# A change to a kernel

A Trainium2 kernel in Tile. Each change is traced through the code before it is run; then its result is given, and at the end why.

## The inputs

From the reference program:

~~~python
kernel_name = 'mk_conv_seq_d2_conv_nhwc512_17ea09'
~~~

The reference program's inputs, by name, type and shape:

~~~text
x: float32 [8, 32, 32, 512]
L0_conv_gn_scale: float32 [512]
L0_conv_gn_bias: float32 [512]
L0_conv_w_qkv: float32 [512, 1536]
L0_conv_b_qkv: float32 [1536]
L0_conv_w_out: float32 [512, 512]
L0_conv_b_out: float32 [512]
L1_conv_ln_g: float32 [512]
L1_conv_ln_b: float32 [512]
L1_conv_wq: float32 [512, 512]
L1_conv_bq: float32 [512]
L1_conv_wv: float32 [512, 512]
L1_conv_bv: float32 [512]
L1_conv_dw_w: float32 [512, 1, 7, 7]
L1_conv_dw_b: float32 [512]
L1_conv_pw_w: float32 [2, 512, 1, 1]
L1_conv_mq_w: float32 [512, 512]
L1_conv_mq_b: float32 [512]
L1_conv_mk_w: float32 [512, 512]
L1_conv_mk_b: float32 [512]
L1_conv_mv_w: float32 [512, 512]
L1_conv_mv_b: float32 [512]
L1_conv_mo_w: float32 [512, 512]
L1_conv_mo_b: float32 [512]
L1_conv_mlp_w: float32 [512, 512]
L1_conv_mlp_b: float32 [512]
~~~

## The kernel

This version passes the check below. Parts that the changes do not touch are left out, as marked.

~~~python
from contextlib import ExitStack
import concourse.bass as bass
import concourse.tile as tile
from concourse import mybir
from concourse.bass import ds, ts
from concourse.masks import make_identity
from concourse._compat import with_exitstack
F32 = mybir.dt.float32
I32 = mybir.dt.int32
AF = mybir.ActivationFunctionType
ALU = mybir.AluOpType
AX = mybir.AxisListType
PSUM = bass.MemoryType.PSUM
DRAM = bass.MemoryType.DRAM
P = 128
B = 8
H = W = 32
S = H * W
C = 512
NC = C // P
NT = S // P
QB = 512
NQB = S // QB
NQT = QB // P
NH = 8
HD = 64
NHP = NH // 2
GRP = 16
G = 16
NS = G * G
KS = 7
SQ = 32
NSQ = P // SQ
PADS = 2
EARLY = 6
PADW = W + 6
PADH = H + 5
class InOrder:
    class Engine:
        def __init__(self, tc, engine):
            self.tc, self.engine = tc, engine
        def __getattr__(self, name):
            op = getattr(self.engine, name)
            def issue(*args, **kwargs):
                return self.tc.keep_in_program_order(op(*args, **kwargs))
            return issue
    def __init__(self, tc):
        self.nc = tc.nc
        for name in ("tensor", "vector", "scalar", "gpsimd", "sync"):
            setattr(self, name, InOrder.Engine(tc, getattr(tc.nc, name)))
    def __getattr__(self, name):
        return getattr(self.nc, name)
class Attention:
    @staticmethod
    def by_blocks(keys):
        return keys.rearrange("p (j q s) -> p s j q", s=NSQ, q=SQ)
    def __init__(self, nc, ident, ps_mm, ps_sc, ps_av, work, dram=None):
        self.nc, self.ident, self.work, self.dram = nc, ident, work, dram
        self.ps_mm, self.ps_sc, self.ps_av = ps_mm, ps_sc, ps_av
        self.av = self.sums = None
    def scores(self, u):
        nc, n = self.nc, u["tiles"]
        nk = 2 * QB // n
        if u["at"] == 0:
            self.sums = self.work.tile([P, NQT, 2], F32, tag="sums", name="sums", bufs=3)
        u["sums"] = self.sums
        sc = [self.ps_sc.tile([P, 2 * QB], F32, tag="sc", name="sc") for _ in range(2)]
# ... lines 68 to 79 left out
        nmax = [self.work.tile([P, NQT], F32, tag="nmax", name="nmax", bufs=6) for _ in range(2)]
# ... lines 81 to 85 left out
        for h in range(2):
            e = self.work.tile([P, 2 * QB], F32, tag="e", name="e", bufs=2)
# ... lines 88 to 94 left out
    def moved(self, u, h):
        nc, shape = self.nc, [P, NSQ, NS // P, NQT, SQ]
        sq = self.work.tile(shape, F32, tag="sq", name="sq", bufs=2)
        nc.vector.transpose(
            sq.rearrange("p s j i q -> p i (s j) q"),
            u["e"][h].rearrange("p (i b q) -> p i b q", i=NQT, q=SQ),
        )
        there = self.dram.tile([P, NSQ, NS // P * QB // NSQ], F32, tag="sq_d", name="sq_d", bufs=4)
        nc.sync.dma_start(there, sq.rearrange("p s j i q -> p s (j i q)"))
        u["et", h] = self.work.tile(shape, F32, tag="et", name="et", bufs=2)
        nc.sync.dma_start(
            u["et", h].rearrange("p r j i q -> p r (j i q)"),
            there.rearrange("(r k) s x -> (k s) r x", r=NSQ),
        )
    def product(self, u):
        self.av = self.ps_av.tile([P, QB], F32, tag="av", name="av")
        av = self.av.rearrange("p (i r q) -> p r i q", i=NQT, q=SQ)
        nkt = NS // P
        for j in range(nkt):
            for h in range(2):
                self.nc.tensor.matmul(
                    av[ds(h * HD, HD)],
                    lhsT=u["v"](j, h),
                    rhs=u["et", h][:, :, j],
                    start=(j == 0),
                    stop=(j == nkt - 1),
                )
    def share(self, sums):
        nc = self.nc
        rs = self.work.tile([P, NQT, 2], F32, tag="rs2", name="rs2", bufs=2)
        nc.vector.reciprocal(rs, sums)
        self.rep = self.work.tile([P, QB], F32, tag="rep", name="rep", bufs=1)
        nc.vector.tensor_copy(
            self.rep.rearrange("p (n d) -> p n d", d=HD),
            rs.rearrange("p i h -> p (i h)").unsqueeze(2).to_broadcast([P, 2 * NQT, HD]),
        )
    def turn(self):
        nc = self.nc
        ps = self.ps_mm.tile([P, QB], F32, tag="mm", name="mm")
        for i in range(NQT):
            nc.tensor.transpose(ps[:, ts(i, P)], self.rep[:, ts(i, P)], self.ident)
        self.inv = self.work.tile([P, QB], F32, tag="inv", name="inv", bufs=1)
        nc.scalar.copy(self.inv, ps)
    def scale(self, out):
        self.nc.vector.tensor_tensor(out, self.av, self.inv, ALU.mult)
class MovedAttention(Attention):
    def push(self, before, after, **u):
# ... lines 142 to 144 left out
        if n == 0:
            self.sq = self.work.tile([P, 2, NSQ, NT, 2, SQ], F32, tag="sq", name="sq")
# ... lines 147 to 154 left out
    def moved(self):
        et = self.work.tile([P, 2, NSQ, NT, 2, SQ], F32, tag="et", name="et")
        for s in range(NSQ):
            for r in range(NSQ):
                self.nc.sync.dma_start(
                    et[ds(s, SQ, NSQ), :, r].rearrange("p h j n q -> p h (j n q)"),
                    self.sq[ts(r, SQ), :, s].rearrange("p h j n q -> p h (j n q)"),
                )
        return et
    def part(self, et, v, half, first):
        if half == 0 and first:
            self.av = self.ps_av.tile([P, QB], F32, tag="av", name="av")
# ... lines 167 to 207 left out
):
# ... lines 209 to 211 left out
    const = ctx.enter_context(tc.tile_pool(name="const", bufs=1))
    dram = ctx.enter_context(tc.tile_pool(name="dram", bufs=1, space=DRAM))
    ps_mm = ctx.enter_context(tc.tile_pool(name="ps_mm", bufs=3, space=PSUM))
    ps_sc = ctx.enter_context(tc.tile_pool(name="ps_sc", bufs=2, space=PSUM))
    ps_av = ctx.enter_context(tc.tile_pool(name="ps_av", bufs=1, space=PSUM))
    ident = const.tile([P, P], F32, tag="ident", name="ident")
    make_identity(nc, ident)
    minus_half = const.tile([P, NC], F32, tag="minus_half", name="minus_half")
    nc.gpsimd.memset(minus_half, -0.5)
    mid = [dram.tile([S, C], F32, tag=f"mid{b}", name=f"mid{b}") for b in range(B)]
    hat_d = [dram.tile([P, NT, C], F32, tag=f"hat{b}", name=f"hat_d{b}") for b in range(B)]
    def mm_tile():
        return ps_mm.tile([P, QB], F32, tag="mm", name="mm")
    def by_chunk(w):
        return w.rearrange("(c p) o -> p c o", p=P)
    def load_w(pool, w, name):
        t = pool.tile([P, NC, w.shape[1]], F32, tag=name, name=name)
        nc.sync.dma_start(t, by_chunk(w))
        return t
    def load_cols(pool, v, name):
        t = pool.tile([P, v.shape[0] // P], F32, tag=name, name=name)
        with nc.allow_non_contiguous_dma(reason="a vector onto partitions"):
            nc.sync.dma_start(t, v.rearrange("(c p) -> p c", p=P))
        return t
    def load_row(pool, v, name):
        t = pool.tile([P, C], F32, tag=name, name=name)
        nc.sync.dma_start(t, v.partition_broadcast(P))
        return t
    def add_cols(dst, w, vec, on_scalar=False):
        n = dst.shape[1]
        ps = mm_tile()
# ... lines 243 to 257 left out
    def add_row(pool, dst, w, vec):
        rep = pool.tile([P, NC, P], F32, tag="rep", name="rep_w", bufs=1)
        nc.vector.tensor_copy(rep, vec.unsqueeze(2).to_broadcast([P, NC, P]))
        ps = mm_tile()
        for c in range(NC):
            nc.tensor.matmul(
                ps, lhsT=rep[:, c, :], rhs=w[:, c, :], start=(c == 0), stop=(c == NC - 1)
            )
        nc.vector.tensor_tensor(dst, ps, dst, ALU.add)
    def rstd(dst, var, eps):
        nc.vector.tensor_scalar(dst, var, eps, None, ALU.add)
        nc.gpsimd.tensor_tensor(dst, dst, minus_half[:, 0 : dst.shape[1]], ALU.pow)
    def project(lhsT, rhs):
        ps = mm_tile()
        out = ps[:, 0 : rhs(0).shape[-1]]
        for c in range(NC):
            nc.tensor.matmul(out, lhsT=lhsT(c), rhs=rhs(c), start=(c == 0), stop=(c == NC - 1))
        return out
    due = []
    def at(place, step):
        due.append((place, len(due), step))
    def run_due(until):
        now = sorted(x for x in due if x[0] < until)
        due[:] = [x for x in due if x[0] >= until]
        for x in now:
            x[2]()
    o_d = [dram.tile([P, NC, NS], F32, tag=f"o{b}", name=f"o_d{b}") for b in range(B)]
    def conv_pad(pad, ps, bq_row, half):
        nc.vector.tensor_tensor(
            pad[:, ds(3 + half * (H // 2), H // 2), ds(3, W)],
            ps.rearrange("p (i j) -> p i j", j=W),
            bq_row.rearrange("p (i j) -> p i j", j=W),
            ALU.add,
        )
    def conv_tap(acc, pad, dww, cb, i, first, part=None):
        u, v = divmod(i, KS)
        tap = dww[:, cb, i : i + 1]
        src = pad[:, ds(u, G, 2), ds(v, G, 2)]
        acc = acc.rearrange("p (i j) -> p i j", j=G)
        if part is not None:
            to = acc if first else part.rearrange("p (i j) -> p i j", j=G)
            nc.scalar.activation(to, src, AF.Copy, scale=tap)
            if not first:
                nc.gpsimd.tensor_tensor(acc, to, acc, ALU.add)
        elif first:
            nc.vector.tensor_scalar(acc, src, tap, None, ALU.mult)
        else:
            nc.vector.scalar_tensor_tensor(acc, src, tap, acc, ALU.mult, ALU.add)
    with ExitStack() as l0:
        wp = l0.enter_context(tc.tile_pool(name="w0", bufs=1))
        work = l0.enter_context(tc.tile_pool(name="work0", bufs=2))
        nc = InOrder(tc)
        NX = 2
        NX_T = 3
        xs = {}
        def load_x(b, t):
            if b < B:
                xs[b, t] = work.tile([P, C], F32, tag="x", name="x", bufs=NX)
                nc.gpsimd.dma_start(xs[b, t], x_tok[b][ts(t, P), :])
        x2 = work.tile([P, NC, QB], F32, tag="xT", name="x2", bufs=NX_T)
        for t in range(NQT):
            xs[0, t] = work.tile([P, C], F32, tag="attT", name="x0", bufs=NQB * NHP)
# ... lines 320 to 322 left out
        wqkv = wp.tile([P, NC, 3 * C], F32, tag="wqkv", name="wqkv")
# ... lines 324 to 330 left out
        def load_weight(w):
            room_w["w"] = work.tile([P, NC, C], F32, tag="w", name="w", bufs=1)
            nc.gpsimd.dma_start(room_w["w"], by_chunk(w))
# ... lines 334 to 337 left out
        gmat = wp.tile([P, P], F32, tag="gmat", name="gmat")
# ... lines 339 to 349 left out
        att = MovedAttention(nc, ident, ps_mm, ps_sc, ps_av, work)
        xTs, qkv = {}, {}
        def norm_steps(b, start, places):
            room = {}
            def turn(t):
                blk, i = divmod(t, NQT)
                if i == 0:
                    xTs[b, blk] = work.tile([P, NC, QB], F32, tag="xT", name="xT", bufs=NX_T)
                if t == 0:
                    room["stats"] = work.tile([P, NC, NT // 2, 6], F32, tag="stats", name="stats", bufs=1)
# ... lines 360 to 367 left out
            def two_tiles(i):
                blk, half = divmod(i, NQT // 2)
                for c in range(NC):
                    nc.vector.bn_stats(
                        room["stats"][:, c, i, :], xTs[b, blk][:, c, ts(half, 2 * P)]
                    )
            def gather():
                mv = room["mv"] = work.tile([P, NC, 2], F32, tag="mv", name="mv")
                stats = room["stats"]
                for c in range(NC):
                    nc.vector.bn_aggr(mv[:, c, :], stats[:, c, :, :].rearrange("p s f -> p (s f)"))
            def means():
                mv = room["mv"]
                ps = mm_tile()
                nc.tensor.matmul(ps[:, 0:NC], lhsT=gmat, rhs=mv[:, :, 0], start=True, stop=True)
                mu = room["mu"] = work.tile([P, NC], F32, tag="mu", name="mu")
                nc.vector.tensor_copy(mu, ps[:, 0:NC])
                dev = room["dev"] = work.tile([P, NC], F32, tag="dev", name="dev")
                nc.vector.tensor_tensor(dev, mv[:, :, 0], mu, ALU.subtract)
                nc.vector.tensor_tensor(dev, dev, dev, ALU.mult)
                nc.vector.tensor_tensor(dev, dev, mv[:, :, 1], ALU.add)
            def deviations():
                ps = mm_tile()
                nc.tensor.matmul(ps[:, 0:NC], lhsT=gmat, rhs=room["dev"], start=True, stop=True)
                room["rs"] = work.tile([P, NC], F32, tag="rs", name="rs")
                rstd(room["rs"], ps[:, 0:NC], 1e-6)
                nc.vector.tensor_tensor(room["rs"], room["rs"], gsc, ALU.mult)
                room["add"] = work.tile([P, NC], F32, tag="nadd", name="nadd")
                nc.vector.tensor_tensor(room["add"], room["mu"], room["rs"], ALU.mult)
                nc.vector.tensor_tensor(room["add"], gbi, room["add"], ALU.subtract)
# ... lines 398 to 418 left out
        def qkv_steps(b, hp, places):
            room = qkv[b, hp] = {}
            def rows(name, w0, bias, blk):
                if name == "q":
                    out = room[name, blk] = work.tile([P, QB], F32, tag=name, name=name, bufs=3)
                elif blk == 0:
                    room[name] = work.tile([P, S], F32, tag=name, name=name)
                xT = xTs[b, blk]
                ps = project(lambda c: wqkv[:, c, ds(w0, P)], lambda c: xT[:, c, :])
                if name == "k":
                    out = room[name].rearrange("p (s j q) -> p s j q", s=NSQ, q=SQ)
                    out, ps = out[:, :, ts(blk, NQT), :], att.by_blocks(ps)
                scale = 1.0 if name == "k" else 1.0 / HD
                nc.scalar.activation(out, ps, AF.Identity, bias=bias, scale=scale)
            def values(t0):
                v = work.tile([P, NQT, P], F32, tag="v", name="v", bufs=3)
# ... lines 435 to 458 left out
        def out_steps(b, attT, places, last=False):
# ... lines 460 to 463 left out
            def row(name, t):
                k = (t if name == "xr" else NT + t) // NQT
                if not last or k >= NX_T:
                    return work.tile([P, C], F32, tag="xr", name=name, bufs=5)
                if k not in rows:
                    rows[k] = work.tile([P, NC, QB], F32, tag="xT", name="rows", bufs=NX_T)
                return rows[k][:, t % NQT, :]
            def fetch(t):
                room[t] = row("xr", t)
                nc.gpsimd.dma_start(room[t], src[:, t, :])
            def add(t):
                nc.gpsimd.tensor_tensor(room[t], room[t], bout, ALU.add)
            def out(t):
                room["ps", t] = project(
                    lambda c: attT[c, t // NQT][:, ts(t % NQT, P)], lambda c: room_w["w"][:, c, :]
                )
            def summed(t):
                xr = room[t]
                nc.vector.tensor_tensor(xr, room["ps", t], xr, ALU.add)
                to_mid.dma_start(dst[:, t, :], xr)
                stats = work.tile([P, 6], F32, tag="stats1", name="stats1", bufs=2)
                mv = room["mv", t] = work.tile([P, 3], F32, tag="mv1", name="mv1", bufs=3)
                nc.vector.bn_stats(stats, xr)
                nc.vector.bn_aggr(mv[:, 0:2], stats)
                rstd(mv[:, 2:3], mv[:, 1:2], 1e-5)
            def norm(t):
                xr, mv = room[t], room["mv", t]
                hat = row("hat", t)
                nc.vector.tensor_scalar(
                    hat, xr, mv[:, 0:1], mv[:, 2:3], ALU.subtract, ALU.mult
                )
                nc.gpsimd.tensor_tensor(hat, hat, lng_row, ALU.mult)
                nc.gpsimd.tensor_tensor(hat, hat, lnb_row, ALU.add)
                to_hat.dma_start(hat_d[b][:, t, :], hat)
            for t in range(NT):
                for place, what in zip(places[t], (fetch, add, out, summed, norm)):
                    at(place, lambda t=t, what=what: what(t))
        def attention_out(attT, hp, qt, n, et, sums, room):
            blk, t = divmod(qt, NQT)
            half = t // 2
            at(n + 0.02, lambda: att.part(et, room["v"], half, True))
            at(n + 1.02, lambda: att.part(et, room["v"], half, False))
            if half == 0:
                return
            def scale():
                t = attT[hp, blk] = work.tile([P, QB], F32, tag="attT", name="attT", bufs=NQB * NHP)
                att.scale(t)
            at(n + 0.9, lambda: att.share(sums))
            at(n + 1.04, att.turn)
            at(n + 1.85, scale)
        def last_places(n, t):
            place = n + (1.1 if t < NQT else 4) + 0.05 * t
            ready = n - 3.5 + 0.1 * t if t < 6 else place - 0.2
            added = ready + 1.3 if t < 6 else place - 0.07
            return ready, added, place, place + 0.001, place + 0.0775
        conv = {}
        def conv_prep():
            conv["bq"] = wp.tile([P, C], F32, tag="bq_x", name="bq_x")
            nc.gpsimd.dma_start(conv["bq"], bq.partition_broadcast(P))
            conv["dww"] = wp.tile([P, NC, KS * KS], F32, tag="dww_x", name="dww_x")
            nc.gpsimd.dma_start(conv["dww"], dw_w.rearrange("(c p) a u v -> p c (a u v)", p=P))
            conv["pad"] = wp.tile([P, PADH, PADW], F32, tag="pad_x", name="pad_x")
            nc.gpsimd.memset(conv["pad"], 0.0)
            conv["part"] = wp.tile([P, 2, NS], F32, tag="part_x", name="part_x")
        def conv_chunk(b, cb, n):
            room = {}
            def operand():
                room["hat"] = work.tile([P, NT, P], F32, tag="hat_x", name="hat_x", bufs=1)
                nc.sync.dma_start(room["hat"], hat_d[b][:, :, ts(cb, P)])
            def fill(par):
                room["ps", par] = project(
                    lambda c: room["hat"][:, par * NC + c, :], lambda c: room_w["w"][:, c, :]
                )
            def fill_end(par):
                conv_pad(conv["pad"], room["ps", par], conv["bq"], par)
            def tap(i, name, part):
                first = name not in room
                if first:
                    room[name] = work.tile([P, NS], F32, tag=name, name=name, bufs=2 if part else 1)
                conv_tap(
                    room[name], conv["pad"], conv["dww"], cb, i, first,
                    conv["part"][:, i % 2, :] if part else None,
                )
            def joined():
                nc.gpsimd.tensor_tensor(room["oa"], room["od"], room["oa"], ALU.add)
                nc.gpsimd.dma_start(o_d[b][:, cb, :], room["oa"])
            loaded, starts, counts, end = conv_plan[cb]
            at(n + loaded, operand)
            for par, place in enumerate(starts):
                at(n + place, lambda par=par: fill(par))
                at(n + int(place) + 0.85 + 0.03 * par, lambda par=par: fill_end(par))
            i = 0
            for unit, by_scalar, by_vector in counts:
                early = by_scalar if unit == end else by_scalar // 2
                for k in range(by_scalar):
                    place = 0.05 + 0.01 * k if k < early else 0.9 + 0.01 * k
                    at(n + unit + place, lambda i=i: tap(i, "oa", True))
                    i += 1
                for k in range(by_vector):
                    place = 0.86 + 0.01 * k if unit != end else 0.1 + 0.01 * k
                    at(n + unit + place, lambda i=i: tap(i, "od", False))
                    i += 1
            assert i == KS * KS
            at(n + end + 0.84, joined)
        conv_plan = [
            (20.5, (24.3, 25.3),
# ... lines 570 to 577 left out
        ]
        per = NHP * NT
        first_places = [
            (-1, -1, 1.3, -1, 0.3, 2.3),
# ... lines 582 to 603 left out
        for b in range(B):
            first = b * per
            for hp in range(1, NHP):
                places = first_places if b == 0 else pair_places
                qkv_steps(b, hp, [first + p for p in places[hp]])
            if b + 1 < B:
                norm_steps(b + 1, first, norm_places)
                qkv_steps(b + 1, 0, [first + per + p for p in pair_places[0]])
            if b > 0:
                chunks = [(b - 2, cb) for cb in range(2, NC)] + [(b - 1, cb) for cb in range(2)]
                if b == 1:
                    at(first + 15.6, lambda: load_weight(wq))
                else:
                    for place, w in ((0.95, w_out), (7.6, wq), (9.95, w_out), (15.6, wq)):
                        at(first + place, lambda w=w: load_weight(w))
                for i, cb in chunks:
                    if 0 <= i < EARLY:
                        conv_chunk(i, cb, first - per * (b - 1 - i))
                if b + 1 == B:
                    at(first + 17.9, lambda: load_weight(w_out))
            for hp in range(NHP):
                for qt in range(NT):
                    n = first + hp * NT + qt
                    if n % per == 0 and b > 0:
                        last, attT = attT, {}
                        out_steps(
                            b - 1, last,
                            [[n + p - 2.4, n + p - 1.4, n + p, int(n + p) + 0.85, n + p + 1.55]
                             for p in out_places],
                        )
                    t = qkv[b, hp]
                    et = att.push(
                        before=lambda n=n: run_due(n + 0.8),
                        after=lambda n=n: run_due(n + 1),
                        tiles=1,
                        at=qt % NQT,
                        q=t["q", qt // NQT][:, ts(qt % NQT, P)],
                        k=t["k"],
                    )
                    if et is not None:
                        attention_out(attT, hp, qt, n + 3, et, att.sums, t)
        out_steps(B - 1, attT, [last_places(B * per, t) for t in range(NT)], last=True)
        run_due(B * per + 100)
    with ExitStack() as l1:
        nc = tc.nc
        def pool(name, bufs=1):
            return l1.enter_context(tc.tile_pool(name=name, bufs=bufs, reuse_waits="tile"))
        first, raw, late, late2, cv, cvhat, wp = (
            pool(n) for n in ("first", "raw", "late", "late2", "cv", "cvhat", "w2")
        )
        work = pool("work1", 2)
        nc = InOrder(tc)
        wq_r = load_w(first, wq, "wq_r")
        wvk = wp.tile([P, NC, C], F32, tag="wvk", name="wvk")
        wvv = wp.tile([P, NC, C], F32, tag="wvv", name="wvv")
        wqq = wp.tile([P, NC, C], F32, tag="wqq", name="wqq")
        bqq, bvk, bvv, bv_c, bq_c, lng, lnb = (
            wp.tile([P, NC], F32, tag=n, name=n)
            for n in ("bqq", "bvk", "bvv", "bv_c", "bq_c", "lng", "lnb")
        )
        dwb = cv.tile([P, NC], F32, tag="dwb", name="dwb")
        dww = cv.tile([P, NC, KS * KS], F32, tag="dww", name="dww")
        pww = cv.tile([P, NC, 2], F32, tag="pww", name="pww")
        def load_small():
            with nc.allow_non_contiguous_dma(reason="small vectors onto partitions"):
                for t, v in (
                    (bvk, mk_b), (bv_c, bv), (bvv, mv_b), (bqq, mq_b), (bq_c, bq), (lng, ln_g),
                    (lnb, ln_b),
                ):
                    nc.sync.dma_start(t, v.rearrange("(c p) -> p c", p=P))
        def load_conv():
            with nc.allow_non_contiguous_dma(reason="small vectors onto partitions"):
                nc.sync.dma_start(dwb, dw_b.rearrange("(c p) -> p c", p=P))
                nc.sync.dma_start(dww, dw_w.rearrange("(c p) a u v -> p c (a u v)", p=P))
                for o in range(2):
                    nc.sync.dma_start(
                        pww[:, :, o], pw_w[o].rearrange("(c p) a b -> p (c a b)", p=P)
                    )
        refs = cv.tile([P, 2, 2], F32, tag="refs", name="refs")
        pid = cv.tile([P, 1], I32, tag="pid", name="pid")
        rc = cv.tile([P, 2], I32, tag="rc", name="rc")
        nc.gpsimd.iota(pid, pattern=[[0, 1]], base=0, channel_multiplier=1)
        nc.vector.tensor_scalar(rc[:, 0:1], pid, 4, None, ALU.logical_shift_right)
        nc.vector.tensor_scalar(rc[:, 1:2], pid, G - 1, None, ALU.bitwise_and)
        for h in range(2):
            nc.vector.tensor_copy(refs[:, h, :], rc)
        nc.vector.tensor_scalar(refs[:, 1, 0:1], refs[:, 1, 0:1], float(P // G), None, ALU.add)
        nc.vector.tensor_scalar(refs, refs, 0.5, 2.0 / G, ALU.add, ALU.mult)
        nc.vector.tensor_scalar(refs, refs, -1.0, None, ALU.add)
        pads = [cv.tile([P, PADH, PADW], F32, tag=f"pad{i}", name=f"pad{i}") for i in range(PADS)]
        for pad in pads:
            nc.gpsimd.memset(pad, 0.0)
        att = Attention(nc, ident, ps_mm, ps_sc, ps_av, work, dram)
        smps = {}
        def prep():
            wT = [work.tile([P, NC, C], F32, tag="attH", name="wT") for _ in range(2)]
            raws = {}
            def fetch(w, name):
                raws[name] = raw.tile([P, NC, C], F32, tag="hat", name="raw", bufs=2)
                nc.sync.dma_start(raws[name], by_chunk(w))
            def turn(w, k, m):
                ps = mm_tile()
                for c in range(NC):
                    nc.tensor.transpose(ps[:, ts(c, P)], w[:, c, ts(m, P)], ident)
                nc.scalar.copy(wT[k][:, m, :], ps)
            def product(dst, k, raw, i):
                ps = project(lambda m: wT[k][:, m, ts(i, P)], lambda m: raw[:, m, :])
                nc.scalar.copy(dst[:, i, :], ps)
            fetch(wv, "wv")
            fetch(mk_w, "mk")
            load_small()
            for m in range(NC):
                turn(wq_r, 0, m)
            for m in range(NC):
                turn(raws["wv"], 1, m)
            fetch(mv_w, "mv")
            for name, k, dst, bias, b_in in (
                ("mk", 1, wvk, bvk, bv_c), ("mv", 1, wvv, bvv, bv_c), ("mq", 0, wqq, bqq, bq_c)
            ):
                for i in range(NC):
                    product(dst, k, raws[name], i)
                    if name == "mq" and i == 0:
                        points(0)
                add_cols(bias, raws[name], b_in, on_scalar=True)
                if name == "mk":
                    fetch(mq_w, "mq")
                if name == "mv":
                    load_late()
        chat, room = {}, {}
        def conv_fetch(b, cb):
            chat[b, cb] = cvhat.tile([P, NT, P], F32, tag="hat", name="hat", bufs=2)
            nc.sync.dma_start(chat[b, cb], hat_d[b][:, :, ts(cb, P)])
        def conv_load(b):
            room[b, "o"] = cv.tile([P, NC, NS], F32, tag="o", name="o")
            nc.sync.dma_start(room[b, "o"], o_d[b][:, :, :])
        def fill(b, cb, par):
            hat = chat[b, cb]
            room["ps"] = project(lambda c: hat[:, par * NC + c, :], lambda c: wq_r[:, c, :])
        def fill_end(cb, par):
            conv_pad(pads[cb % PADS], room["ps"], bq_row, par)
        def tap(b, cb, i):
            if i == 0:
                room["chunk"] = cv.tile([P, NS], F32, tag="chunk", name="chunk", bufs=2)
            conv_tap(room["chunk"], pads[cb % PADS], dww, cb, i, i == 0)
            if i == KS * KS - 1:
                nc.gpsimd.dma_start(o_d[b][:, cb, :], room["chunk"])
        def conv_gelu(b):
            o = room[b, "o"]
            for cb in range(NC):
                nc.scalar.activation(o[:, cb, :], o[:, cb, :], AF.Gelu, bias=dwb[:, cb : cb + 1])
        def offsets(b):
            o = room[b, "o"]
            ps = mm_tile()
            for h in range(2):
                for cb in range(NC):
                    nc.tensor.matmul(
                        ps[:, ts(h, 2)], lhsT=o[:, cb, ts(h, P)], rhs=pww[:, cb, :],
                        start=(cb == 0), stop=(cb == NC - 1),
                    )
            room["th"] = cv.tile([P, 4], F32, tag="th", name="th")
            nc.scalar.activation(room["th"], ps[:, 0:4], AF.Tanh)
        def targets(b):
            room[b, "ii"], room[b, "wt"] = corners(room["th"])
        def gather(b, h):
            for k in range(4):
                row = room["row", k] = cv.tile([P, C], F32, tag="row", name="row", bufs=4)
                nc.gpsimd.indirect_dma_start(
                    out=row,
                    out_offset=None,
                    in_=mid[b][:, :],
                    in_offset=bass.IndirectOffsetOnAxis(ap=room[b, "ii"][:, k, h : h + 1], axis=0),
                )
        def sample(b, h):
            if h == 0:
                smps[b] = cv.tile([P, 2, C], F32, tag="smp", name="smp")
            s = smps[b][:, h, :]
            for k in range(4):
                row, weight = room["row", k], room[b, "wt"][:, k, h : h + 1]
                if k == 0:
                    nc.vector.tensor_scalar(s, row, weight, None, ALU.mult)
                else:
                    nc.vector.scalar_tensor_tensor(s, row, weight, s, ALU.mult, ALU.add)
        def points(b):
            conv_load(b)
            conv_gelu(b)
            offsets(b)
            targets(b)
            for h in range(2):
                gather(b, h)
                sample(b, h)
        def corners(th):
            vt = nc.vector
            def small(name, dt=F32):
                return cv.tile([P, 4], dt, tag=name, name=name)
            co = small("co")
            vt.tensor_tensor(co, th, refs.rearrange("p h o -> p (h o)"), ALU.add)
            vt.tensor_scalar(co, co, 1.0, G / 2.0, ALU.add, ALU.mult)
            vt.tensor_scalar(co, co, 1.0, 0.5 * (W - 1), ALU.add, ALU.mult)
            ci = small("ci", I32)
            vt.tensor_copy(ci, co)
            cf = small("cf")
            vt.tensor_copy(cf, ci)
            up = small("up")
            vt.tensor_tensor(up, cf, co, ALU.is_gt)
            c2 = cv.tile([P, 2, 4], F32, tag="c2", name="c2")
            vt.tensor_tensor(c2[:, 0, :], cf, up, ALU.subtract)
            vt.tensor_scalar(c2[:, 1, :], c2[:, 0, :], 1.0, None, ALU.add)
            w2 = cv.tile([P, 2, 4], F32, tag="w2", name="w2")
            vt.tensor_tensor(w2[:, 1, :], co, c2[:, 0, :], ALU.subtract)
            vt.tensor_scalar(w2[:, 0, :], w2[:, 1, :], -1.0, 1.0, ALU.mult, ALU.add)
            cl = cv.tile([P, 2, 4], F32, tag="cl", name="cl")
            vt.tensor_scalar(cl, c2, 0.0, float(W - 1), ALU.max, ALU.min)
            inside = cv.tile([P, 2, 4], F32, tag="inside", name="inside")
            vt.tensor_tensor(inside, cl, c2, ALU.is_equal)
            vt.tensor_tensor(w2, w2, inside, ALU.mult)
            cl4 = cl.rearrange("p a (h o) -> p a h o", o=2)
            w4 = w2.rearrange("p a (h o) -> p a h o", o=2)
            wt = cv.tile([P, 4, 2], F32, tag="wt", name="wt")
            fi = cv.tile([P, 4, 2], F32, tag="fi", name="fi")
            for k in range(4):
                ax, ay = k % 2, k // 2
                vt.tensor_tensor(wt[:, k, :], w4[:, ax, :, 1], w4[:, ay, :, 0], ALU.mult)
                vt.scalar_tensor_tensor(
                    fi[:, k, :], cl4[:, ay, :, 0], float(W), cl4[:, ax, :, 1], ALU.mult, ALU.add
                )
            ii = cv.tile([P, 4, 2], I32, tag="ii", name="ii")
            vt.tensor_copy(ii, fi)
            return ii, wt
        hat, keys, vals, queries, attH = {}, {}, {}, {}, {}
        def fetch_hat(hi):
            hat[hi] = raw.tile([P, NC, C], F32, tag="hat", name="hat_h", bufs=2)
            nc.sync.dma_start(hat[hi], hat_d[hi // 2][:, ts(hi % 2, NC), :])
        def sampled(b, c, s0, n):
            return smps[b][:, c % 2, ds(2 * s0 + c // 2, n, 2)]
        def key_step(b, hp):
            if hp == 0:
                keys[b] = late.tile([P, NHP, NS], F32, tag="keys", name="keys", bufs=2)
            ps = project(lambda c: wvk[:, c, ts(hp, P)], lambda c: sampled(b, c, 0, NS))
            nc.scalar.activation(
                keys[b][:, hp, :].rearrange("p (s j q) -> p s j q", s=NSQ, q=SQ),
                att.by_blocks(ps), AF.Identity, bias=bvk[:, hp : hp + 1],
            )
        def value_step(b, t):
            if t == 0:
                vals[b] = late2.tile([P, 2, C], F32, tag="vals", name="vals", bufs=2)
            ps = project(lambda c: sampled(b, c, t * P, P), lambda c: wvv[:, c, :])
            nc.scalar.copy(vals[b][:, t, :], ps)
        def query_step(hi, hp):
            q = queries[hi, hp] = work.tile([P, QB], F32, tag="q", name="q")
            ps = project(lambda c: wqq[:, c, ts(hp, P)], lambda c: hat[hi][:, c, :])
            nc.scalar.activation(q, ps, AF.Identity, bias=bqq[:, hp : hp + 1])
        def tmp(name, bufs):
            return work.tile([P, C], F32, tag=name, name=name, bufs=bufs)
        def back_steps(hi, start, step, tail=False):
            b, half = divmod(hi, 2)
            xs = mid[b].rearrange("(t p e) c -> e t p c", e=2, p=P)[half]
            outs = out_tok[b].rearrange("(t p e) c -> e t p c", e=2, p=P)[half]
            xr, z, zn, zT, res = {}, {}, {}, {}, {}
            def fetch(t):
                xr[t] = tmp("xr", 4)
                nc.sync.dma_start(xr[t], xs[t])
            def add(t):
                nc.gpsimd.tensor_tensor(xr[t], xr[t], bo_row, ALU.add)
            def joined(t):
                ps = project(lambda c: attH[hi][:, c, ts(t, P)], lambda c: wo[:, c, :])
                z[t] = tmp("z", 5)
                nc.vector.tensor_tensor(z[t], ps, xr[t], ALU.add)
                stats = work.tile([P, 6], F32, tag="stats", name="stats")
                mv = xr["mv", t] = work.tile([P, 3], F32, tag="mv", name="mv")
                nc.vector.bn_stats(stats, z[t])
                nc.vector.bn_aggr(mv[:, 0:2], stats)
                rstd(mv[:, 2:3], mv[:, 1:2], 1e-5)
            def norm(t):
                zn[t], mv = tmp("zn", 2), xr["mv", t]
                nc.vector.tensor_scalar(
                    zn[t], z[t], mv[:, 0:1], mv[:, 2:3], ALU.subtract, ALU.mult
                )
            def turned(t):
                ps = mm_tile()
                for c in range(NC):
                    nc.tensor.transpose(ps[:, ts(c, P)], zn[t][:, ts(c, P)], ident)
                zT[t] = tmp("zT", 2)
                nc.scalar.copy(zT[t], ps)
            def mlp(t):
                res["ps", t] = project(lambda c: zT[t][:, ts(c, P)], lambda c: wm[:, c, :])
            def biased(t):
                res[t] = tmp("res", 3)
                nc.vector.tensor_tensor(res[t], res["ps", t], bm_row, ALU.add)
            def gelu(t):
                nc.scalar.activation(res[t], res[t], AF.Gelu)
            def end(t):
                nc.gpsimd.tensor_tensor(res[t], res[t], z[t], ALU.add)
                nc.gpsimd.dma_start(outs[t], res[t])
            for t in range(NC):
                n, pair = start + step * t, start + step * (t - t % 2)
                places = (pair - 0.7, pair - 0.5), (n + 0.12, n + 0.47), (n + 0.6, n + 0.72, n + 0.95)
                if tail:
                    places = (n - 0.7, n - 0.6), (n, n + 0.01), (n + 0.11, n + 0.12, n + 0.125)
                steps = (fetch, add), (joined, norm), (turned, mlp, biased)
                for place, what in zip(sum(places, ()), sum(steps, ())):
                    at(place, lambda t=t, what=what: what(t))
                if t % 2 == 1:
                    for what, after in ((gelu, 0.96), (end, 0.97)):
                        for i in (t - 1, t):
                            at(n + (0.13 if tail else after), lambda i=i, what=what: what(i))
        def unit_steps(n):
            hi, hp = divmod(n, NHP)
            b = hi // 2
            u = dict(tiles=NQT, at=0, v=lambda j, h: vals[b][:, j, ds((2 * hp + h) * HD, HD)])
            def scores():
                u["q"], u["k"] = queries.pop((hi, hp)), keys[b][:, hp, :]
                u["e"] = att.scores(u)
            def scale():
                if hp == 0:
                    attH[hi] = work.tile([P, NHP, QB], F32, tag="attH", name="attH")
                att.scale(attH[hi][:, hp, :])
            at(n, scores)
            at(n + 0.11, lambda: att.moved(u, 0))
            at(n + 0.13, lambda: att.moved(u, 1))
            at(n + 0.54, lambda: att.share(u["sums"]))
            at(n + 0.62, att.turn)
            at(n + 1.09, lambda: att.product(u))
            at(n + 1.1, scale)
            if n + 1 < 2 * B * NHP:
                at(n + 0.17, lambda: query_step(*divmod(n + 1, NHP)))
        def conv_counts():
            taps = (B - EARLY) * NC * KS * KS
            return [0, 0] + [9] * (taps // 9) + [taps % 9]
        def conv_places():
            places = []
            for n, count in enumerate(conv_counts()):
                for j in range(count):
                    x = j / count
                    x = 0.26 + 0.2 * x / 0.45 if x < 0.45 else 0.57 + 0.36 * (x - 0.45) / 0.55
                    places.append(n + x)
            taps = KS * KS
            return [places[i : i + taps] for i in range(0, len(places), taps)]
        def conv_steps():
            chunks, filled = conv_places(), -2
            for k, places in enumerate(chunks):
                b, cb = EARLY + k // NC, k % NC
                free = max(filled, chunks[k - PADS][-1] if k >= PADS else filled)
                slots = [n + 0.49 for n in range(60) if free < n + 0.49 < places[0] - 0.05]
                slots = (slots[:2] if k < PADS else slots[-2:]) if len(slots) > 1 else [slots[0], slots[0] + 0.26]
                filled = slots[1]
                at(slots[0] - 1.8, lambda b=b, cb=cb: conv_fetch(b, cb))
                for par, place in enumerate(slots):
                    at(place, lambda b=b, cb=cb, par=par: fill(b, cb, par))
                    at(place + 0.04, lambda cb=cb, par=par: fill_end(cb, par))
                for i, place in enumerate(places):
                    at(place, lambda b=b, cb=cb, i=i: tap(b, cb, i))
        def point_steps(b):
            last = 2 * NHP * b - NHP
            at(last - 1.5, lambda: conv_load(b))
            at(last - 0.035, lambda: conv_gelu(b))
            at(last + 0.535, lambda: offsets(b))
            at(last + 0.75, lambda: targets(b))
            for h, (p0, p1) in enumerate(((0.8, 1.3), (1.31, 1.7))):
                at(last + p0, lambda h=h: gather(b, h))
                at(last + p1, lambda h=h: sample(b, h))
            first = 2 * NHP * b
            for hp, place in enumerate((-1.82, -1.81, 0.48, 2.18)):
                at(max(first + place, last + 2.18), lambda hp=hp: key_step(b, hp))
            for t, place in enumerate((-0.82, 0.11)):
                at(first + place, lambda t=t: value_step(b, t))
        def load_late():
            nonlocal bq_row, wo, wm, bo_row, bm_row
            bq_row = load_row(wp, bq, "bq_row")
            wo = load_w(late2, mo_w, "wo")
            wm = load_w(late2, mlp_w, "wm")
            bo_row = load_row(late, mo_b, "bo_row")
            bm_row = load_row(late2, mlp_b, "bm_row")
            load_conv()
        def rows():
            add_row(work, bo_row, wo, bvv)
            add_row(work, bm_row, wm, lnb)
        def scaled():
            for c in range(NC):
                nc.vector.tensor_scalar(wm[:, c, :], wm[:, c, :], lng[:, c : c + 1], None, ALU.mult)
        bq_row = wo = wm = bo_row = bm_row = None
        prep()
        fetch_hat(0)
        fetch_hat(1)
        for hp in range(NHP):
            key_step(0, hp)
        for t in range(2):
            value_step(0, t)
        query_step(0, 0)
        at(0.2, rows)
        at(0.21, scaled)
        for n in range(2 * B * NHP):
            unit_steps(n)
        conv_steps()
        for b in range(1, B):
            point_steps(b)
        for hi in range(2 * B):
            if hi > 1:
                at(NHP * (hi - 1) - 1, lambda hi=hi: fetch_hat(hi))
            if hi + 1 < 2 * B:
                back_steps(hi, NHP * (hi + 1), 1)
            else:
                back_steps(hi, NHP * (hi + 1) + 0.2, 0.1, tail=True)
        run_due(float("inf"))
_INS = [
    "x", "L0_conv_gn_scale", "L0_conv_gn_bias", "L0_conv_w_qkv", "L0_conv_b_qkv", "L0_conv_w_out",
    "L0_conv_b_out", "L1_conv_ln_g", "L1_conv_ln_b", "L1_conv_wq", "L1_conv_bq", "L1_conv_wv",
    "L1_conv_bv", "L1_conv_dw_w", "L1_conv_dw_b", "L1_conv_pw_w", "L1_conv_mq_w", "L1_conv_mq_b",
    "L1_conv_mk_w", "L1_conv_mk_b", "L1_conv_mv_w", "L1_conv_mv_b", "L1_conv_mo_w",
    "L1_conv_mo_b", "L1_conv_mlp_w", "L1_conv_mlp_b",
]
_OUTS = [((B, H, W, C), "float32")]
def kernel(**inputs):
# ... lines 1016 to 1022 left out
    for name in _INS:
        a = _np.ascontiguousarray(inputs[name])
        arrays[f"in_{name}_dram"] = a
        args.append(nc.dram_tensor(f"in_{name}_dram", a.shape, _mybir.dt.from_np(a.dtype), kind="ExternalInput").ap())
    for i, (shape, dtype) in enumerate(_OUTS):
        dt = _mybir.dt.from_np(_np.dtype(dtype))
        args.append(nc.dram_tensor(f"out_{i}_dram", shape, dt, kind="ExternalOutput").ap())
    with _tile.TileContext(nc) as tc:
        attention_then_deformable_attention(tc, *args)
    r = _run(nc, [arrays], core_ids=[0])
    return r.results[0]["out_0_dram"]
~~~

## The check

Each version is built for the chip and then run in the instruction-level simulator with its race detector on. The run must end, and the outputs must be finite and agree with the reference within bounds. A version can fail by a data race, a semaphore race, a deadlock, NaN or inf, wrong values, a read of memory that it has not written, or a refusal by the build. The simulator fills memory that was never written with NaN and refuses most reads of bytes that still belong to an earlier tile. Tile gives a tile its slot at its first write; tiles of one tag take their slots in the order in which the code first writes them, while other ready work may be reordered; a deadlock over slots is found when the kernel is built.

## Change 1, to the kernel above

~~~diff
--- before.py
+++ after.py
@@ -693,6 +693,7 @@
         pads = [cv.tile([P, PADH, PADW], F32, tag=f"pad{i}", name=f"pad{i}") for i in range(PADS)]
         for pad in pads:
             nc.gpsimd.memset(pad, 0.0)
+        parts = cv.tile([P, 2, NS], F32, tag="parts", name="parts")
         att = Attention(nc, ident, ps_mm, ps_sc, ps_av, work, dram)
         smps = {}
         def prep():
@@ -739,14 +740,16 @@
         def fill(b, cb, par):
             hat = chat[b, cb]
             room["ps"] = project(lambda c: hat[:, par * NC + c, :], lambda c: wq_r[:, c, :])
-        def fill_end(cb, par):
-            conv_pad(pads[cb % PADS], room["ps"], bq_row, par)
-        def tap(b, cb, i):
+        def fill_end(lane, par):
+            conv_pad(pads[lane], room["ps"], bq_row, par)
+        def tap(b, cb, i, lane):
             if i == 0:
-                room["chunk"] = cv.tile([P, NS], F32, tag="chunk", name="chunk", bufs=2)
-            conv_tap(room["chunk"], pads[cb % PADS], dww, cb, i, i == 0)
+                room["chunk", lane] = cv.tile([P, NS], F32, tag="chunk", name="chunk", bufs=PADS)
+            chunk = room["chunk", lane]
+            part = parts[:, i % 2, :] if lane else None
+            conv_tap(chunk, pads[lane], dww, cb, i, i == 0, part)
             if i == KS * KS - 1:
-                nc.gpsimd.dma_start(o_d[b][:, cb, :], room["chunk"])
+                nc.gpsimd.dma_start(o_d[b][:, cb, :], chunk)
         def conv_gelu(b):
             o = room[b, "o"]
             for cb in range(NC):
@@ -754,14 +757,16 @@
         def offsets(b):
             o = room[b, "o"]
             ps = mm_tile()
+            for cb in range(NC):
+                nc.tensor.matmul(
+                    ps[0:2, 0:NS], lhsT=pww[:, cb, :], rhs=o[:, cb, :],
+                    start=(cb == 0), stop=(cb == NC - 1),
+                )
+            th = cv.tile([2, NS], F32, tag="th", name="th")
+            nc.scalar.activation(th, ps[0:2, 0:NS], AF.Tanh)
+            room["th"] = mm_tile()[:, 0:4]
             for h in range(2):
-                for cb in range(NC):
-                    nc.tensor.matmul(
-                        ps[:, ts(h, 2)], lhsT=o[:, cb, ts(h, P)], rhs=pww[:, cb, :],
-                        start=(cb == 0), stop=(cb == NC - 1),
-                    )
-            room["th"] = cv.tile([P, 4], F32, tag="th", name="th")
-            nc.scalar.activation(room["th"], ps[:, 0:4], AF.Tanh)
+                nc.tensor.transpose(room["th"][:, ts(h, 2)], th[:, ts(h, P)], ident[0:2, 0:2])
         def targets(b):
             room[b, "ii"], room[b, "wt"] = corners(room["th"])
         def gather(b, h):
@@ -866,7 +871,7 @@
                 nc.gpsimd.tensor_tensor(xr[t], xr[t], bo_row, ALU.add)
             def joined(t):
                 ps = project(lambda c: attH[hi][:, c, ts(t, P)], lambda c: wo[:, c, :])
-                z[t] = tmp("z", 5)
+                z[t] = tmp("z", 4)
                 nc.vector.tensor_tensor(z[t], ps, xr[t], ALU.add)
                 stats = work.tile([P, 6], F32, tag="stats", name="stats")
                 mv = xr["mv", t] = work.tile([P, 3], F32, tag="mv", name="mv")
@@ -892,20 +897,21 @@
             def gelu(t):
                 nc.scalar.activation(res[t], res[t], AF.Gelu)
             def end(t):
-                nc.gpsimd.tensor_tensor(res[t], res[t], z[t], ALU.add)
-                nc.gpsimd.dma_start(outs[t], res[t])
+                (nc.vector if tail else nc.gpsimd).tensor_tensor(res[t], res[t], z[t], ALU.add)
+                (nc.sync if tail else nc.gpsimd).dma_start(outs[t], res[t])
             for t in range(NC):
                 n, pair = start + step * t, start + step * (t - t % 2)
-                places = (pair - 0.7, pair - 0.5), (n + 0.12, n + 0.47), (n + 0.6, n + 0.72, n + 0.95)
+                places = (pair - 0.7, pair - 0.5), (n + 0.05, n + 0.13), (n + 0.6, n + 0.72, n + 0.95)
                 if tail:
-                    places = (n - 0.7, n - 0.6), (n, n + 0.01), (n + 0.11, n + 0.12, n + 0.125)
+                    turn = n + 0.15 + 0.005 * (t > 0)
+                    places = (n - 0.7, n - 0.6), (n, n + 0.01), (turn, n + 0.25, n + 0.26)
                 steps = (fetch, add), (joined, norm), (turned, mlp, biased)
                 for place, what in zip(sum(places, ()), sum(steps, ())):
                     at(place, lambda t=t, what=what: what(t))
-                if t % 2 == 1:
-                    for what, after in ((gelu, 0.96), (end, 0.97)):
-                        for i in (t - 1, t):
-                            at(n + (0.13 if tail else after), lambda i=i, what=what: what(i))
+                ends = [t - 1, t] if t % 2 and not tail else [t] if tail else []
+                for what, after in ((gelu, 0.96), (end, 0.97)):
+                    for i in ends:
+                        at(n + (after - 0.69 if tail else after), lambda i=i, what=what: what(i))
         def unit_steps(n):
             hi, hp = divmod(n, NHP)
             b = hi // 2
@@ -918,53 +924,52 @@
                     attH[hi] = work.tile([P, NHP, QB], F32, tag="attH", name="attH")
                 att.scale(attH[hi][:, hp, :])
             at(n, scores)
-            at(n + 0.11, lambda: att.moved(u, 0))
-            at(n + 0.13, lambda: att.moved(u, 1))
-            at(n + 0.54, lambda: att.share(u["sums"]))
+            at(n + 0.12, lambda: att.moved(u, 0))
+            at(n + 0.14, lambda: att.moved(u, 1))
+            at(n + 0.2, lambda: att.share(u["sums"]))
             at(n + 0.62, att.turn)
-            at(n + 1.09, lambda: att.product(u))
-            at(n + 1.1, scale)
-            if n + 1 < 2 * B * NHP:
+            last = n + 1 == 2 * B * NHP
+            at(n + (1.9 if last else 1.15), lambda: att.product(u))
+            at(n + (1.905 if last else 1.155), scale)
+            if not last:
                 at(n + 0.17, lambda: query_step(*divmod(n + 1, NHP)))
-        def conv_counts():
-            taps = (B - EARLY) * NC * KS * KS
-            return [0, 0] + [9] * (taps // 9) + [taps % 9]
-        def conv_places():
-            places = []
-            for n, count in enumerate(conv_counts()):
-                for j in range(count):
-                    x = j / count
-                    x = 0.26 + 0.2 * x / 0.45 if x < 0.45 else 0.57 + 0.36 * (x - 0.45) / 0.55
-                    places.append(n + x)
-            taps = KS * KS
-            return [places[i : i + taps] for i in range(0, len(places), taps)]
         def conv_steps():
-            chunks, filled = conv_places(), -2
-            for k, places in enumerate(chunks):
-                b, cb = EARLY + k // NC, k % NC
-                free = max(filled, chunks[k - PADS][-1] if k >= PADS else filled)
-                slots = [n + 0.49 for n in range(60) if free < n + 0.49 < places[0] - 0.05]
-                slots = (slots[:2] if k < PADS else slots[-2:]) if len(slots) > 1 else [slots[0], slots[0] + 0.26]
-                filled = slots[1]
-                at(slots[0] - 1.8, lambda b=b, cb=cb: conv_fetch(b, cb))
-                for par, place in enumerate(slots):
-                    at(place, lambda b=b, cb=cb, par=par: fill(b, cb, par))
-                    at(place + 0.04, lambda cb=cb, par=par: fill_end(cb, par))
-                for i, place in enumerate(places):
-                    at(place, lambda b=b, cb=cb, i=i: tap(b, cb, i))
+            for lane, chunks in enumerate(((0, 3, 6), (1, 2, 4, 5, 7))):
+                free = 0.5 + lane
+                for k in chunks:
+                    b, cb = EARLY + k // NC, k % NC
+                    first = next(n for n in range(60) if n + 0.49 > free)
+                    fills = [first + 0.49, first + 0.55]
+                    at(fills[0] - 1.8, lambda b=b, cb=cb: conv_fetch(b, cb))
+                    for par, place in enumerate(fills):
+                        at(place, lambda b=b, cb=cb, par=par: fill(b, cb, par))
+                        at(place + 0.02, lambda lane=lane, par=par: fill_end(lane, par))
+                    unit = int(fills[1]) + 1
+                    i = 0
+                    while i < KS * KS:
+                        points = unit % (2 * NHP) in range(NHP, NHP + 3)
+                        count = 7 if lane else 3 if points else 5
+                        for j in range(count):
+                            if i == KS * KS:
+                                break
+                            place = 0.156 + 0.002 * j if lane else 0.25 + 0.01 * j
+                            at(unit + place, lambda b=b, cb=cb, i=i, lane=lane: tap(b, cb, i, lane))
+                            free = unit + place
+                            i += 1
+                        unit += 1
         def point_steps(b):
             last = 2 * NHP * b - NHP
             at(last - 1.5, lambda: conv_load(b))
             at(last - 0.035, lambda: conv_gelu(b))
             at(last + 0.535, lambda: offsets(b))
             at(last + 0.75, lambda: targets(b))
-            for h, (p0, p1) in enumerate(((0.8, 1.3), (1.31, 1.7))):
+            for h, (p0, p1) in enumerate(((0.8, 1.22), (1.23, 2.22))):
                 at(last + p0, lambda h=h: gather(b, h))
                 at(last + p1, lambda h=h: sample(b, h))
             first = 2 * NHP * b
-            for hp, place in enumerate((-1.82, -1.81, 0.48, 2.18)):
-                at(max(first + place, last + 2.18), lambda hp=hp: key_step(b, hp))
-            for t, place in enumerate((-0.82, 0.11)):
+            for hp, place in enumerate((-0.82, -0.815, 0.185, 1.18)):
+                at(first + place, lambda hp=hp: key_step(b, hp))
+            for t, place in enumerate((-0.81, 0.18)):
                 at(first + place, lambda t=t: value_step(b, t))
         def load_late():
             nonlocal bq_row, wo, wm, bo_row, bm_row
@@ -1000,9 +1005,9 @@
             if hi > 1:
                 at(NHP * (hi - 1) - 1, lambda hi=hi: fetch_hat(hi))
             if hi + 1 < 2 * B:
-                back_steps(hi, NHP * (hi + 1), 1)
+                back_steps(hi, NHP * (hi + 1) + 1, 1)
             else:
-                back_steps(hi, NHP * (hi + 1) + 0.2, 0.1, tail=True)
+                back_steps(hi, NHP * (hi + 1) + 1, 0.1, tail=True)
         run_due(float("inf"))
 _INS = [
     "x", "L0_conv_gn_scale", "L0_conv_gn_bias", "L0_conv_w_qkv", "L0_conv_b_qkv", "L0_conv_w_out",
~~~

### Trace

1. The hunks, in order.
 - (a) A new `parts` tile, [P,2,NS], in `cv`.
 - (b) `fill_end` and `tap` take a lane. The chunk is kept as `room["chunk", lane]`, with bufs=PADS=2.
 - (c) `offsets` swaps its operands: a [2,256] PSUM product, a Tanh into a [2,NS] SBUF `th`, then two transposes into a second mm bank.
 - (d) Tag `z` goes from 5 to 4 buffers.
 - (e) The tail's `end` moves to vector and sync, and the back-step places change.
 - (f) The places of `moved`, `share`, `product` and `scale` change.
 - (g) `conv_steps` is rewritten as two lanes.
 - (h) The sample, key and value places change.
 - (i) `back_steps` starts one unit later.

2. Lanes by hand. Could `conv_load(6)` at 42.5 or `conv_load(7)` at 50.5 read chunks not yet stored?
 - Lane 0, k=0: `n + 0.49 > 0.5` gives n=1, fills 1.49 and 1.55, unit 2. Taps accumulate 5,10,13,16,19,24,29,34,39,44,47,49, so the last is at 13.26.
 - k=3: fills 13.49, taps units 14 to 25, last 25.26. k=6: fills 25.49, last 37.26.
 - Lane 1 takes 7 taps a unit. k=1 has fills 2.49 and units 3 to 9, last 9.168. k=2 runs 10 to 16, k=4 17 to 23, k=5 24 to 30, k=7 31 to 37.
 - Batch 6 (k=0..3) ends by 25.26 and batch 7 by 37.26. All 49 indices of each chunk are issued, and k=0..7 each appear once. Both loads come later.

3. Buffers of the lanes. `chunk` has two slots. k=2 is first written at 10.156, after k=1 ends at 9.168. k=3 at 14.25 follows k=0's end at 13.26, and k=4 at 17.156 follows k=2's at 16.168. One live chunk per lane. Slots come from a free pool, so the lanes need not alternate. `cvhat` fetches fall at -0.31, 0.69, 7.69, 11.69, 14.69, 21.69, 23.69 and 28.69; at most two lie between fetch and second fill. The shared `room["ps"]` is consumed 0.02 after each fill. Lane 0 fills in units 1, 13, 25 and lane 1 in 2, 9, 16, 23, 30, so neither replaces the other's.

4. `conv_tap` with `part`. At i=0 `to = acc`, written by ScalarE; no read of `parts`. At i=1 ScalarE writes `parts[:, 1, :]` and GpSimd adds it into the chunk. At i=3 the same half is rewritten, ordered behind the add by Tile's tracking. All operands are SBUF, legal for GpSimd. The pad is rewritten only after its own lane's last tap.

5. `offsets`. `lhsT=pww[:, cb, :]` is [128,2] and `rhs=o[:, cb, :]` is [128,256], so the output is [2,256], 1 KiB of one bank. Tanh writes all of `th`. Each transpose takes [2,128] with `ident[0:2, 0:2]` and gives [128,2] at columns 2h, the old (h o) layout that `refs` is added to. The second transpose's clear touches bits, not data, as the Trainium skill's PSUM page states, so columns 0:2 survive. `vt.tensor_tensor(co, th, refs...)` has one PSUM input on VectorE, which is legal. Columns 0:4 are all written.

6. Does holding that mm bank exhaust three buffers? It lives from last+0.535 to last+0.75. In between come a fill at 0.55 consumed at 0.57, `turned` at 0.6, `turn` at 0.62, and `mlp` at 0.72 held to 0.95. The peak is three or fewer, and `corners` on vector needs no later bank.

7. Attention places. `share` at n+0.2 comes after `scores` has made `sums`. `rep` has one buffer, shared with `add_row`. For n=0 both `rows` and `share` are at 0.2; the tie is broken by `len(due)`, and `at(0.2, rows)` was registered first, so both `rep_w` tiles finish before `share` takes the slot. `turn` at n+0.62 follows `scale` of the previous unit at n+0.155, so `self.inv` and its single slot are right.

8. The tag `et` has two slots. Unit n's pair is read by `product` at n+1.15, yet unit n+1's `moved` is issued at n+1.12 and n+1.14. Does that close a cycle?
 - The sync queue's load `nc.sync.dma_start(u["et", h]...)` waits for `product(n)`, which is on TensorE.
 - `product(n)` needs `et` of unit n (sync, a unit earlier), `vals`, and the single `av` slot, freed by `scale(n-1)` at n+0.155. TensorE's work ahead of it is `scores(n+1)` and `joined` at 0.05, whose `xr` was fetched earlier. None needs a sync transfer behind the blocked load.
 - VectorE's two transposes need `sq` slots. Unit n's stores have gone out ahead, and unit n+1 uses two.
 - So with order kept per engine there is no cycle. `InOrder` wraps each engine, but the body of `keep_in_program_order` is not printed; a global order would deadlock here. This is the remaining risk.

9. Does `product` read the right `et`? Each `u` has its own dict entry, so in `product` `self.av` alone is shared: written at n+1.15, scaled at n+1.155. For n=63 this is 64.9 and 64.905, before `joined` at 65.0.

10. `attH` has two slots. Tile hi is allocated at 4hi+1.155, complete at 4hi+4.155, read from 4hi+5.05 to 4hi+8.05. hi+2 is allocated at 4hi+9.155. It holds.

11. Back steps. `z` of a pair ends at 1.97 and the next starts at 2.05. In the tail four fit: z0 ends at 65.28. `zn` in the tail: norm at 65.01, 65.11, 65.21, 65.31 and turned at 65.15, 65.255, 65.355, 65.455; zn2 finds zn0 released, zn3 finds zn1. `gelu` at n+0.27 follows `biased` at n+0.26. The `ends` expression covers each t once in both modes.

12. Samples and keys. Row buffers: gather h1 at 1.23 follows sample h0 at 1.22. Sample h1 at 8b-1.78 precedes key_step at 8b-0.82. Keys hp 2 and 3 come at 0.185 and 1.18, before scores at 2 and 3. Values come at -0.81 and 0.18, before 1.15. The single `smp` slot is last read at 8(b-1)+1.18, before 8b-2.78.

13. Space. `parts` +2048, `z` -2048, `th` 16 to 1024. Large tiles of the second phase after the change: fixed and weight pools 61968, `cv` 30464+2048+1024, `cvhat` 8192, `w2` 26624, `work` 79872, total 210192. Printed small tiles add about 1.2 KB, giving near 211.4 KB of about 212,800 bytes. It fits narrowly; some lines of `scores` and `add_cols` are left out, so this is not closed fully.

14. Left out in part: `scores`, `add_cols`, `kernel`, and first-phase functions; the verdict does not rest on them. No certain fault was met. The riskiest new access is the `et` load issued ahead of the previous `product`; it is closed by `product(n)` depending on no later sync transfer. Next is the narrow space. The forecast is a pass, with deadlock as the likeliest alternative.

Verdict before the run: it passes the check (chance of passing: 77 in 100).

### Result

The version passed the check. It also gave the right result on a Trainium2 chip.

## Why change 1 passed

A near version produced NaN or inf:

~~~text
NonfiniteError: o_d7_99 has 32768 nan elements, 25%
~~~

From that version to this one:

~~~diff
--- before.py
+++ after.py
@@ -936,17 +936,18 @@
         def conv_steps():
             for lane, chunks in enumerate(((0, 3, 6), (1, 2, 4, 5, 7))):
-                unit, left, free = 3, 0, 0.3
+                free = 0.5 + lane
                 for k in chunks:
                     b, cb = EARLY + k // NC, k % NC
-                    fills = [n + 0.49 for n in range(60) if n + 0.49 > free][:2]
+                    first = next(n for n in range(60) if n + 0.49 > free)
+                    fills = [first + 0.49, first + 0.55]
                     at(fills[0] - 1.8, lambda b=b, cb=cb: conv_fetch(b, cb))
                     for par, place in enumerate(fills):
                         at(place, lambda b=b, cb=cb, par=par: fill(b, cb, par))
-                        at(place + 0.04, lambda lane=lane, par=par: fill_end(lane, par))
+                        at(place + 0.02, lambda lane=lane, par=par: fill_end(lane, par))
                     unit = int(fills[1]) + 1
                     i = 0
                     while i < KS * KS:
                         points = unit % (2 * NHP) in range(NHP, NHP + 3)
-                        count = 6 if lane else 2 if points else 4
+                        count = 7 if lane else 3 if points else 5
                         for j in range(count):
                             if i == KS * KS:
~~~

The place most easily broken is the DRAM hand-over of conv chunks. `conv_load(7)` is at 8·7 − 4 − 1.5 = 50.5. All four chunks of `o_d[7]` must be stored by then, because a load issued earlier in program order cannot wait for a store written later.

Here `fills = [first + 0.49, first + 0.55]` puts both fills in one unit, and `count = 7 if lane else 3 if points else 5` ends lane 0 at 37.26 and lane 1 at 37.168. Batch 6 is complete at 25.26, before its load at 42.5.

The near version spent two units on fills and took `6 if lane else 2 if points else 4`. Its lane 0 ends k=0 at 17.25, k=3 at 34.25 and k=6 at 51.25, after the load. Its lane 1 ends k=7 at 50.156, just in time. Exactly one of four chunks was missing: 128·256 = 32768 elements, 25% of `o_d7`, as the message says. The rule, that unwritten memory holds NaN, comes from the check's text.

By the code, the near version also filled both lanes at 0.49 and 1.49 before either `fill_end`, so the shared `room["ps"]` gave lane 0 the wrong product (its effect alone: not run). The changed version staggers the lanes with `free = 0.5 + lane`, and no fill unit is shared.

The trace in hindsight. The forecast was right. Step 2 decided it: its last taps, 25.26 and 37.26, recount correctly against the loads at 42.5 and 50.5. Step 3 closes the shared `room["ps"]` correctly.

Step 6 is false where it says "In between come a fill at 0.55 consumed at 0.57". `offsets` runs in units 8b − 4, and the fills fall in units 1, 13, 25 and 2, 9, 16, 23, 30, so none coincides.

Step 1 (i) holds for all but the tail, whose start moves from +0.2 to +1, which is 0.8 of a unit. Step 14 ranks the early `et` load as riskiest; the near run shows that the chunk deadline is what slightly different counts and fills break, though this version meets it with 13 units to spare. Step 8 rested on the unprinted body of `keep_in_program_order`, and step 13 on left-out lines. The pass settles both: no deadlock, and the space fits.

To carry over. When a schedule of numbered places is rewritten, run each lane's counts to its last store and compare that place with the place of the first load of the same DRAM tensor. Check also that a name shared by the lanes is consumed before the other lane sets it.
